# A change to a kernel

A Trainium2 kernel in Tile for eight cores. Each change is traced through the code before it is run; then its result is given, and at the end why.

## The inputs

From the reference program:

~~~python
kernel_name = 'mk_vit_tower_postln_d1_tok_img1024_r4_7b78d6'
~~~

The reference program's inputs, by name, type and shape, before any split over the cores:

~~~text
x: bfloat16 [128, 3, 64, 64]
L0_tok_W1: bfloat16 [768, 256]
L0_tok_b1: bfloat16 [256]
L0_tok_W2: bfloat16 [256, 256]
L0_tok_b2: bfloat16 [256]
L0_attn_mu_x: bfloat16 [256]
L0_attn_Wx1: bfloat16 [160, 256]
L0_attn_Wx2: bfloat16 [256, 160]
L0_attn_x_bias: bfloat16 [5, 256]
L0_attn_Wr: bfloat16 [128, 256]
L0_attn_Wk: bfloat16 [128, 256]
L0_attn_Wv: bfloat16 [256, 256]
L0_attn_Wg: bfloat16 [256, 256]
L0_attn_Ww1: bfloat16 [64, 256]
L0_attn_Ww2: bfloat16 [128, 64]
L0_attn_bw2: bfloat16 [128]
L0_attn_bonus: bfloat16 [4, 32]
L0_attn_ln_w: bfloat16 [64]
L0_attn_ln_b: bfloat16 [64]
L0_attn_Wo: bfloat16 [256, 256]
L0_ffn_w1: bfloat16 [1024, 256]
L0_ffn_conv_w: bfloat16 [1024, 1, 3]
L0_ffn_conv_b: bfloat16 [1024]
L0_ffn_w2: bfloat16 [256, 1024]
~~~

## The kernel

This version passes the check below.

~~~python
import numpy as np
import ml_dtypes
import concourse.bass as bass
from concourse import masks, mybir
from concourse.replica_groups import get_cc_xor_peer_info
FP32 = mybir.dt.float32
BF16 = mybir.dt.bfloat16
FP16 = mybir.dt.float16
INT32 = mybir.dt.int32
ALU = mybir.AluOpType
ACT = mybir.ActivationFunctionType
AX = mybir.AxisListType
ALL = ("core_a", "core_b", "hbm")
RND = 1536.0
def input_shard_spec():
    return {
        "x": (ALL, None, None, None),
        "L0_ffn_w1": (ALL, None),
        "L0_ffn_w2": (None, ALL),
        "L0_ffn_conv_w": (ALL, None, None),
    }
def _consts():
    p = np.arange(128)
    ident = np.eye(128, dtype=np.float32)
    m = np.zeros((128, 352), np.float32)
    for c in range(128):
        i, t = c // 16, c % 16
        lo = 16 * i
        if t < 8:
            us = range(lo + t + 1, lo + 8)
        else:
            us = range(lo + 8, lo + t)
        m[list(us), c] = 1
        b8 = 8 * (c // 8)
        t8 = c % 8
        us = range(c + 1, b8 + 4) if t8 < 4 else range(b8 + 4, c)
        m[list(us), 128 + c] = 1
    for b in range(32):
        a = 4 * b
        m[a + 1, 256 + 3 * b + 0] = 1
        m[a + 2, 256 + 3 * b + 1] = 1
        m[[a + 1, a + 2], 256 + 3 * b + 2] = 1
    s, t = p[:, None], p[None, :]
    maska = ((s // 16) == (t // 16)).astype(np.float32)
    maskb = ((s // 4) == (t // 4)).astype(np.float32)
    blob = np.concatenate([m, maska, maskb], axis=1).astype(ml_dtypes.bfloat16)
    cmat = ident - ((s // 64) == (t // 64)).astype(np.float32) / 64
    id16 = np.eye(128, dtype=np.float16).view(ml_dtypes.bfloat16)
    c256 = (np.eye(256, dtype=np.float32) - 1.0 / 256).reshape(2, 128, 256).transpose(1, 0, 2).reshape(128, 512)
    return np.concatenate([blob, id16, cmat.astype(ml_dtypes.bfloat16), c256.astype(ml_dtypes.bfloat16)], axis=1)
I8 = mybir.dt.int8
def kernel(tc, ins, outs):
    nc = tc.nc
    V, S, T, G = nc.vector, nc.scalar, nc.tensor, nc.gpsimd
    out = outs[0]
    GROUP = [list(range(8))]
    ET = mybir.EngineType
    def W(k):
        return ins[k][tuple(slice(None) for _ in ins[k].shape)]
    blob = nc.inline_tensor(_consts(), name="kconsts")
    with (
        tc.tile_pool(name="cst", bufs=1) as cst,
        tc.tile_pool(name="wk", bufs=2) as wk,
        tc.tile_pool(name="ps", bufs=8, space=bass.MemoryType.PSUM) as psp,
        tc.manual_schedule(engines={ET.PE, ET.Activation, ET.DVE, ET.Pool}),
    ):
        def ps(shape, dt=FP32):
            return psp.tile(shape, dt, name="ps", tag="ps")
        def sb(shape, dt, name):
            return cst.tile(shape, dt, name=name)
        def act(o, i, **kw):
            S.activation(o, i, ACT.Copy, **kw)
        xin = sb([128, 3, 512], BF16, "xin")
        ident_t = sb([128, 128], BF16, "ident_t")
        masks.make_identity(nc, ident_t[:])
        cb2 = sb([128, 864], BF16, "cb2")
        w1t = sb([128, 6, 256], BF16, "w1t")
        fw1 = sb([128, 256], BF16, "fw1")
        fw2 = sb([128, 2, 128], BF16, "fw2")
        cw = sb([128, 3], BF16, "cw")
        w2t = sb([128, 2, 256], BF16, "w2t")
        wx1 = sb([80, 2, 256], BF16, "wx1")
        wx2 = sb([128, 2, 256], BF16, "wx2")
        vec = sb([13, 128], BF16, "vec")
        lnwb = sb([128, 2, 64], BF16, "lnwb")
        cen256 = sb([128, 2, 256], BF16, "cen256")
        eps = sb([128, 1], FP32, "eps")
        nrnd = sb([128, 128], FP16, "nrnd")
        wrk = sb([128, 2, 256], BF16, "wrk")
        ww1 = sb([128, 256], BF16, "ww1")
        ww2 = sb([128, 128], BF16, "ww2")
        ww2T = sb([128, 128], BF16, "ww2T")
        wv = sb([128, 2, 256], BF16, "wv")
        wg = sb([128, 2, 256], BF16, "wg")
        wo = sb([128, 2, 256], BF16, "wo")
        bpad = sb([128, 512], BF16, "bpad")
        cpad = sb([128, 1024], BF16, "cpad")
        z = sb([128, 512], BF16, "z")
        half = sb([128, 256], BF16, "half")
        one = sb([128, 256], BF16, "one")
        onef = sb([128, 128], FP32, "onef")
        nhalf = sb([128, 4], FP32, "nhalf")
        phalf = sb([128, 1], FP32, "phalf")
        xv = W("x").rearrange("b c (q r) w -> (b c q) (r w)", q=8).rearrange("(n p) f -> p n f", p=128)
        for n in range(3):
            nc.sync.dma_start(out=xin[:, n], in_=xv[:, n])
        w1v = W("L0_tok_W1").rearrange("(c p) d -> p c d", p=128)
        nc.sync.dma_start(out=w1t[:, 0:3], in_=w1v[:, 0:3])
        nc.sync.dma_start(out=w1t[:, 3:6], in_=w1v[:, 3:6])
        nc.sync.dma_start(out=fw1[:], in_=W("L0_ffn_w1"))
        nc.sync.dma_start(out=fw2[:], in_=W("L0_ffn_w2").rearrange("(c p) d -> p c d", p=128))
        nc.sync.dma_start(out=wx1[:], in_=W("L0_attn_Wx1").rearrange("(c p) d -> p c d", p=80))
        nc.sync.dma_start(out=w2t[:], in_=W("L0_tok_W2").rearrange("(c p) d -> p c d", p=128))
        nc.sync.dma_start(out=wx2[:, :, 0:160], in_=W("L0_attn_Wx2").rearrange("(c p) d -> p c d", p=128))
        nc.sync.dma_start(out=wrk[:, 0, :], in_=W("L0_attn_Wr"))
        nc.sync.dma_start(out=wrk[:, 1, :], in_=W("L0_attn_Wk"))
        nc.sync.dma_start(out=ww1[0:64, :], in_=W("L0_attn_Ww1"))
        nc.sync.dma_start(out=ww2[:, 0:64], in_=W("L0_attn_Ww2"))
        nc.sync.dma_start(out=cb2[:], in_=blob[:, 0:864])
        nc.sync.dma_start(out=wv[:], in_=W("L0_attn_Wv").rearrange("(c p) d -> p c d", p=128))
        nc.sync.dma_start(out=wg[:], in_=W("L0_attn_Wg").rearrange("(c p) d -> p c d", p=128))
        nc.sync.dma_start(out=wo[:], in_=W("L0_attn_Wo").rearrange("(c p) d -> p c d", p=128))
        for i, k in enumerate(("L0_attn_ln_w", "L0_attn_ln_b")):
            nc.sync.dma_start(out=lnwb[:, i], in_=W(k).unsqueeze(0).to_broadcast([128, 64]))
        nc.sync.dma_start(out=cen256[:].rearrange("p e c -> p (e c)"), in_=blob[:, 864:1376])
        V.memset(z[:], 0.0)
        V.memset(bpad[:], 0.0)
        G.dma_start(out=bpad[0:1, 0:256], in_=W("L0_tok_b1").unsqueeze(0))
        G.dma_start(out=bpad[0:1, 256:512], in_=W("L0_tok_b2").unsqueeze(0))
        G.dma_start(out=vec[0:2, :], in_=W("L0_attn_mu_x").rearrange("(c p) -> c p", p=128))
        G.dma_start(out=vec[2:3, :], in_=W("L0_attn_bonus").rearrange("h k -> (h k)").unsqueeze(0))
        G.dma_start(out=vec[3:13, :], in_=W("L0_attn_x_bias").rearrange("n (h p) -> (n h) p", p=128))
        ident = ident_t[:]
        msel = cb2[:, 0:352]
        maskab = cb2[:, 352:608]
        id16 = cb2[:, 608:736].bitcast(FP16)
        cmat = cb2[:, 736:864]
        asum = sb([128, 2], FP32, "asum")
        easum = sb([128, 8, 2], FP32, "easum")
        wall1 = sb([128, 8, 768], BF16, "wall1")
        wall2 = sb([128, 8, 256], FP16, "wall2")
        ecoll = tc.collective(replica_groups=GROUP, shared_outs=[easum[:]], sems=1)
        ecc = ecoll.__enter__()
        hz = sb([128, 2, 16, 17], BF16, "hz")
        ka1 = sb([128, 256], BF16, "ka1")
        ka2a = sb([128, 256], BF16, "ka2a")
        ka2b = sb([128, 256], BF16, "ka2b")
        ra1 = sb([128, 256], BF16, "ra1")
        ra2 = sb([128, 256], BF16, "ra2")
        kz = sb([128, 1028], BF16, "kz")
        rb = sb([128, 64, 16], BF16, "rb")
        thw = sb([128, 256], BF16, "thw")
        wx1T = sb([128, 2, 256], BF16, "wx1T")
        wx1m = sb([128, 2, 256], BF16, "wx1m")
        V.memset(one[:], 1.0)
        V.memset(half[:], 0.5)
        V.memset(nhalf[:], -0.5)
        V.memset(phalf[:], 0.5)
        V.memset(eps[:], 1e-5)
        V.memset(nrnd[:], -RND)
        V.memset(onef[:], 1.0)
        V.memset(ww2T[:], 0.0)
        V.memset(kz[:], 0.0)
        G.dma_start(out=cw[:], in_=W("L0_ffn_conv_w").rearrange("p o j -> p (o j)"))
        G.dma_start(out=ww2T[64:65, :], in_=W("L0_attn_bw2").unsqueeze(0))
        xqT = sb([128, 2, 3, 2, 128], BF16, "xqT")
        G.memset(hz[:, :, :, 0:1], 0.0)
        def warm(n, cols=512):
            w = ps([128, 512])
            for _ in range(n):
                T.matmul(w[:, 0:cols], lhsT=z[:, 0:128], rhs=z[:, 0:cols], start=True, stop=True)
        xT = sb([128, 4, 384], BF16, "xT")
        xr = sb([128, 3, 4, 128], BF16, "xr")
        warm(4)
        for n in range(3):
            V.tensor_scalar(xr[:, n].rearrange("p g (r w) -> p g r w", r=8),
                            xin[:, n, :].rearrange("p (r g w) -> p g r w", r=8, g=4), 0.5, None, ALU.mult)
        for n in range(3):
            ns = slice(n * 128, (n + 1) * 128)
            if n < 2:
                pt = ps([128, 4, 128], BF16)
                for gw in range(4):
                    T.transpose(pt[:, gw, :], xr[:, n, gw, :], ident)
                if n == 0:
                    act(xT[:, :, ns], pt[:])
                else:
                    V.tensor_copy(xT[:, :, ns], pt[:])
            else:
                for u in range(2):
                    pt = ps([128, 2, 128], BF16)
                    for gw in range(2):
                        T.transpose(pt[:, gw, :], xr[:, n, 2 * u + gw, :], ident)
                    if u == 0:
                        act(xT[:, 0:2, ns], pt[:])
                    else:
                        V.tensor_copy(xT[:, 2:4, ns], pt[:])
        warm(2, 256)
        xTv = xT[:].rearrange("p w (b c g h) -> p c h b g w", b=16, c=3, g=4)
        V.tensor_reduce(asum[:, 0:1], fw1[:], AX.X, ALU.add, apply_absolute_value=True)
        V.tensor_reduce(asum[:, 1:2], fw2[:].rearrange("p a b -> p (a b)"), AX.X, ALU.add, apply_absolute_value=True)
        for t_ in (ww1[64:128, :], ww2[:, 64:128], wx2[:, :, 160:256], thw[:], wx1T[:, :, 160:256], wx1m[:, :, 160:256], ka1[:]):
            V.memset(t_, 0.0)
        (recv,) = ecc.sems
        einc = ecc.remote_dma_broadcast_einops(easum[:], asum[:], remote_sem=recv, repeat="R p f -> S p R f")
        ecc.wait_inc(recv, einc, acquire=[easum[:]])
        ecoll.__exit__(None, None, None)
        G.memset(cpad[:], 0.0)
        G.dma_start(out=cpad[0:1, :], in_=W("L0_ffn_conv_b").unsqueeze(0))
        dg = sb([128, 3, 128], BF16, "dg")
        for j in range(3):
            G.tensor_scalar(dg[:, j, :], ident, cw[:, j:j + 1], 1.0, ALU.mult, ALU.mult)
        G.memset(thw[64:65, :], 1.0)
        G.memset(xqT[:, :, 0].rearrange("p g k (i t) -> p g k i t", t=16)[:, :, :, :, 0:1], 0.0)
        G.memset(xqT[:, :, 2].rearrange("p g k (i t) -> p g k i t", t=16)[:, :, :, :, 15:16], 0.0)
        for t_ in (ra1, ra2, rb):
            G.memset(t_[:], 0.0)
        wcoll = tc.collective(replica_groups=GROUP, shared_outs=[wall1[:], wall2[:]], sems=2)
        wcc = wcoll.__enter__()
        th1 = sb([128, 2, 256], BF16, "th1")
        hs = sb([128, 2, 256], BF16, "hs")
        for d in range(2):
            p1 = ps([128, 256])
            for c in range(3):
                for h2 in range(2):
                    T.matmul(p1[:], lhsT=w1t[:, 2 * c + h2, d * 128:(d + 1) * 128], rhs=xTv[:, c, h2],
                             start=(c == 0 and h2 == 0), stop=False)
            T.matmul(p1[:], lhsT=bpad[:, d * 128:(d + 1) * 128], rhs=half[:], start=False, stop=True)
            S.activation(th1[:, d], p1[:], ACT.Tanh)
            V.scalar_tensor_tensor(hs[:, d], th1[:, d], 1.0, p1[:], ALU.add, ALU.mult)
            if d == 0:
                pv = ps([128, 13], BF16)
                T.transpose(pv[:], vec[:], ident[0:13, 0:13])
                vcol = sb([128, 13], FP32, "vcol")
                omu = sb([128, 2], FP32, "omu")
                V.tensor_copy(vcol[:], pv[:])
                V.tensor_scalar(omu[:], vcol[:, 0:2], -1.0, 1.0, ALU.mult, ALU.add)
        pa = [ps([128, 2, 160], BF16) for _ in range(2)]
        for c in range(2):
            for h in range(2):
                for i in range(2):
                    T.transpose(pa[c][:, h, i * 80:(i + 1) * 80], wx1[:, i, h * 128:(h + 1) * 128], ident[0:80, 0:80])
        for h in range(2):
            act(wx1T[:, h, 0:160], pa[0][:, h, :], scale=omu[:, h:h + 1])
            V.tensor_scalar(wx1m[:, h, 0:160], pa[1][:, h, :], vcol[:, h:h + 1], None, ALU.mult)
        p2 = [ps([128, 256]) for _ in range(2)]
        for e in range(2):
            T.matmul(p2[e][:], lhsT=bpad[:, 256 + e * 128:256 + (e + 1) * 128], rhs=one[:], start=True, stop=False)
        for d in range(2):
            for e in range(2):
                T.matmul(p2[e][:], lhsT=w2t[:, d, e * 128:(e + 1) * 128], rhs=hs[:, d, :], start=False, stop=(d == 1))
        wx2T = sb([128, 256], BF16, "wx2T")
        wx2Tb = sb([128, 256], BF16, "wx2Tb")
        wrkT = sb([128, 2, 2, 128], BF16, "wrkT")
        ww1T = sb([128, 2, 128], BF16, "ww1T")
        wvT = sb([128, 2, 256], BF16, "wvT")
        wgT = sb([128, 2, 256], BF16, "wgT")
        wsh1 = sb([128, 768], BF16, "wsh1")
        wsh2 = sb([128, 256], FP16, "wsh2")
        pb = ps([128, 2, 256], BF16)
        for c in range(2):
            for h in range(2):
                T.transpose(pb[:, c, h * 128:(h + 1) * 128], wx2[:, h, c * 128:(c + 1) * 128], ident)
        pc = ps([128, 1024], BF16)
        for h in range(2):
            T.transpose(pc[:, 512 + h * 128:640 + h * 128], ww1[:, h * 128:(h + 1) * 128], ident)
        T.transpose(pc[:, 768:896], ww2[:], ident)
        for h in range(2):
            for i in range(2):
                o = (h * 2 + i) * 128
                T.transpose(pc[:, o:o + 128], wrk[:, i, h * 128:(h + 1) * 128], ident)
        wm = sb([128, 2], FP32, "wm")
        ws = sb([128, 2], FP32, "ws")
        wd = sb([128, 2], FP32, "wd")
        tq = sb([128, 2, 256], I8, "tq")
        wq = sb([128, 2, 256], BF16, "wq")
        hcur = [hz[:, e, :, 1:17] for e in range(2)]
        hprv = [hz[:, e, :, 0:16] for e in range(2)]
        act(hcur[0], p2[0][:].rearrange("p (i t) -> p i t", t=16))
        V.tensor_copy(hcur[1], p2[1][:].rearrange("p (i t) -> p i t", t=16))
        dT = sb([128, 2, 256], BF16, "dT")
        V.tensor_tensor(dT[:].rearrange("p e (i t) -> p e i t", t=16), hz[:, :, :, 0:16], hz[:, :, :, 1:17], ALU.subtract)
        for t_ in (ka2a, ka2b):
            V.memset(t_[:], 0.0)
        act(wx2T[:], pb[:, 0, :])
        act(ww1T[:].rearrange("p a b -> p (a b)"), pc[:, 512:768])
        act(ww2T[0:64, :], pc[0:64, 768:896])
        xp = sb([128, 2, 256], BF16, "xp")
        def p3(j):
            p = ps([128, 256])
            for h in range(2):
                T.matmul(p[:], lhsT=wx1T[:, h, j * 128:(j + 1) * 128], rhs=hcur[h], start=(h == 0), stop=False)
                T.matmul(p[:], lhsT=wx1m[:, h, j * 128:(j + 1) * 128], rhs=hprv[h], start=False, stop=(h == 1))
            S.activation(xp[:, j, :], p[:], ACT.Tanh)
        dm = sb([128, 5, 2, 256], BF16, "dm")
        def dmix(n, pn):
            for h in range(2):
                V.scalar_tensor_tensor(dm[:, n, h], pn[:, h], vcol[:, 3 + 2 * n + h:4 + 2 * n + h], dT[:, h], ALU.add, ALU.mult)
        def dmix_pool(n, pn):
            mub = wk.tile([128, 2, 256], BF16, name="mub")
            for h in range(2):
                S.activation(mub[:, h], pn[:, h], ACT.Identity, bias=vcol[:, 3 + 2 * n + h:4 + 2 * n + h])
            G.tensor_tensor(dm[:, n], mub[:], dT[:], ALU.mult)
        p3(0)
        V.tensor_copy(wrkT[:].rearrange("p a b c -> p (a b c)"), pc[:, 0:512])
        V.tensor_copy(wx2Tb[:], pb[:, 1, :])
        pm = ps([128, 16])
        T.matmul(pm[:], lhsT=onef[:], rhs=easum[:].rearrange("p r i -> p (r i)"), start=True, stop=True)
        V.tensor_reduce(wm[:], pm[:].rearrange("p (r i) -> p i r", i=2), AX.X, ALU.add)
        V.tensor_scalar(wm[:], wm[:], 1.0 / 262144, 1e-5, ALU.mult, ALU.max)
        V.reciprocal(ws[:], wm[:])
        pwv = ps([128, 2, 256])
        for h in range(2):
            for o in range(2):
                T.matmul(pwv[:, h, o * 128:(o + 1) * 128], lhsT=wv[:, o, h * 128:(h + 1) * 128], rhs=cmat, start=True, stop=True)
        pwg = ps([128, 2, 256], BF16)
        for h in range(2):
            for o in range(2):
                T.transpose(pwg[:, h, o * 128:(o + 1) * 128], wg[:, o, h * 128:(h + 1) * 128], ident)
        act(wvT[:], pwv[:])
        pn = [None] * 5
        for n in (1, 0, 2, 3):
            pn[n] = ps([128, 2, 256])
        for h in range(2):
            for n in (1, 0, 2, 3):
                T.matmul(pn[n][:, h, :], lhsT=wx2T[n * 32:(n + 1) * 32, h * 128:(h + 1) * 128],
                         rhs=xp[n * 32:(n + 1) * 32, 0, :], start=True, stop=True, tile_position=(n * 32, 0))
        dmix(1, pn[1])
        dmix(0, pn[0])
        pw1 = ps([128, 256])
        for h in range(2):
            T.matmul(pw1[:], lhsT=ww1T[:, h, :], rhs=hcur[h], start=(h == 0), stop=False)
        prk = [ps([128, 256]) for _ in range(2)]
        for i in range(2):
            for h in range(2):
                T.matmul(prk[i][:], lhsT=wrkT[:, h, i, :], rhs=hcur[h], start=(h == 0), stop=False)
        for h in range(2):
            T.matmul(pw1[:], lhsT=ww1T[:, h, :], rhs=dm[:, 1, h, :], start=False, stop=(h == 1))
        dmix_pool(3, pn[3])
        G.tensor_scalar(tq[:, 0], fw1[:], ws[:, 0:1], 1.0, ALU.mult, ALU.mult)
        G.tensor_scalar(tq[:, 1], fw2[:].rearrange("p a b -> p (a b)"), ws[:, 1:2], 1.0, ALU.mult, ALU.mult)
        hT = sb([128, 2, 256], BF16, "hT")
        for e in range(2):
            G.tensor_copy(hT[:, e].rearrange("p (i t) -> p i t", t=16), hcur[e])
        act(wgT[:], pwg[:])
        S.activation(thw[0:64, :], pw1[0:64, :], ACT.Tanh)
        p3(1)
        wes = []
        for g in range(2):
            pw = ps([128, 128])
            T.matmul(pw[:], lhsT=thw[:, g * 128:(g + 1) * 128], rhs=ww2T[:], start=True, stop=True)
            wf = wk.tile([128, 128], FP32, name="wf")
            S.activation(wf[:], pw[:], ACT.Exp)
            if g == 0:
                dmix(2, pn[2])
            wb = wk.tile([128, 128], BF16, name="wb")
            V.tensor_scalar(wb[:], wf[:], 1e30, None, ALU.min)
            wes.append(wb)
        rk = sb([128, 2, 256], BF16, "rk")
        for i in range(2):
            for h in range(2):
                T.matmul(prk[i][:], lhsT=wrkT[:, h, i, :], rhs=dm[:, 2 * i, h, :], start=False, stop=(h == 1))
            act(rk[:, i], prk[i][:])
        eD = []
        for g in range(2):
            pd = ps([128, 352])
            T.matmul(pd[:], lhsT=wes[g][:], rhs=msel, start=True, stop=True)
            e = wk.tile([128, 352], BF16, name="eD")
            S.activation(e[:], pd[:], ACT.Exp, scale=-1.0)
            eD.append(e)
        pwo = ps([128, 2, 256])
        for h in range(2):
            for o in range(2):
                T.matmul(pwo[:, h, :], lhsT=wo[:, o, h * 128:(h + 1) * 128], rhs=cen256[:, o, :], start=(o == 0), stop=(o == 1))
        woT = sb([128, 2, 256], BF16, "woT")
        rT4 = rk[:, 0, :].rearrange("p (b t) -> p b t", t=4)
        V.tensor_scalar(rb[:, :, 0:16:5], rT4, vcol[:, 2:3], None, ALU.mult)
        V.tensor_copy(rb[:, :, 1:12:5], rT4[:, :, 1:4])
        G.tensor_copy(kz[:].rearrange("p (j c) -> p j c", j=4)[:, :, 0:256:4], rk[:, 1, :].rearrange("p (b t) -> p t b", t=4))
        V.tensor_scalar(wq[:], tq[:], 1.0, -1.0, ALU.min, ALU.max)
        pn[4] = ps([128, 2, 256])
        for h in range(2):
            T.matmul(pn[4][:, h, :], lhsT=wx2Tb[:, h * 128:(h + 1) * 128], rhs=xp[:, 1, :], start=True, stop=True)
        dmix_pool(4, pn[4])
        tgs = [None] * 2
        vt, sgs, sgTs = [None] * 2, [None] * 2, [None] * 2
        def vproj(g):
            ts = slice(g * 128, (g + 1) * 128)
            pv_ = ps([128, 256])
            for h in range(2):
                T.matmul(pv_[:], lhsT=hT[:, h, ts], rhs=wvT[:, h, :], start=(h == 0), stop=False)
            for h in range(2):
                T.matmul(pv_[:], lhsT=dm[:, 3, h, ts], rhs=wvT[:, h, :], start=False, stop=(h == 1))
            v_ = wk.tile([128, 256], BF16, name="v_")
            act(v_[:], pv_[:])
            vt[g] = v_
        def gproj(g):
            ts = slice(g * 128, (g + 1) * 128)
            pg_ = ps([128, 256])
            for h in range(2):
                T.matmul(pg_[:], lhsT=hT[:, h, ts], rhs=wgT[:, h, :], start=(h == 0), stop=False)
            for h in range(2):
                T.matmul(pg_[:], lhsT=dm[:, 4, h, ts], rhs=wgT[:, h, :], start=False, stop=(h == 1))
            tg = wk.tile([128, 256], BF16, name="tg")
            S.activation(tg[:], pg_[:], ACT.Tanh, scale=0.5)
            zg = pg_
            if g == 1:
                zg = wk.tile([128, 256], BF16, name="zg")
                act(zg[:], pg_[:])
            sg = wk.tile([128, 256], BF16, name="sg")
            sgs[g] = sg
            tgs[g] = (tg, zg)
        def gate(g, eng):
            tg, zg = tgs[g]
            if eng is V:
                V.scalar_tensor_tensor(sgs[g][:], tg[:], 1.0, zg[:], ALU.add, ALU.mult)
            else:
                G.tensor_scalar(tg[:], tg[:], 1.0, 1.0, ALU.add, ALU.mult)
                G.tensor_tensor(sgs[g][:], tg[:], zg[:], ALU.mult)
        def sgt(g):
            p = ps([128, 2, 128], BF16)
            for b in range(2):
                T.transpose(p[:, b, :], sgs[g][:, b * 128:(b + 1) * 128], ident)
            t = wk.tile([128, 2, 128], BF16, name="sgT")
            act(t[:], p[:])
            sgTs[g] = t
        vproj(0)
        i16 = lambda a: a.rearrange("p (i t) -> p i t", t=16)
        i8 = lambda a: a.rearrange("p (i t) -> p i t", t=8)
        def mults(g):
            e = eD[g]
            ts = slice(g * 128, (g + 1) * 128)
            rg, kg = rk[:, 0, ts], rk[:, 1, ts]
            e1, e2 = e[:, 0:128], e[:, 128:256]
            e3 = e[:, 256:352].rearrange("p (b t) -> p b t", t=3)
            bs = slice(g * 32, (g + 1) * 32)
            r4 = rg.rearrange("p (b t) -> p b t", t=4)
            V.tensor_tensor(i16(ka1[:, ts])[:, :, 0:8], i16(e1)[:, :, 0:8], i16(kg)[:, :, 0:8], ALU.mult)
            V.tensor_tensor(i16(ra1[:, ts])[:, :, 8:16], i16(e1)[:, :, 8:16], i16(rg)[:, :, 8:16], ALU.mult)
            V.tensor_tensor(i16(ka2a[:, ts])[:, :, 0:4], i16(e2)[:, :, 0:4], i16(kg)[:, :, 0:4], ALU.mult)
            V.tensor_tensor(i16(ka2b[:, ts])[:, :, 8:12], i16(e2)[:, :, 8:12], i16(kg)[:, :, 8:12], ALU.mult)
            V.tensor_tensor(i8(ra2[:, ts])[:, :, 4:8], i8(e2)[:, :, 4:8], i8(rg)[:, :, 4:8], ALU.mult)
            V.tensor_tensor(rb[:, bs, 2:8:5], r4[:, :, 2:4], e3[:, :, 0:2], ALU.mult)
            V.tensor_tensor(rb[:, bs, 3:4], r4[:, :, 3:4], e3[:, :, 2:3], ALU.mult)
        sABs = [wk.tile([128, 4, 2, 128], BF16, name="sAB") for _ in range(2)]
        def score(g, hd):
            ts = slice(g * 128, (g + 1) * 128)
            bs = slice(g * 32, (g + 1) * 32)
            pAB = ps([128, 2, 128])
            hp = slice(hd * 32, (hd + 1) * 32)
            tp = (hd * 32, 0)
            oA = pAB[:, 0, :]
            T.matmul(oA, lhsT=ka1[hp, ts], rhs=ra1[hp, ts], start=True, stop=False, tile_position=tp, skip_group_check=True)
            T.matmul(i16(oA)[:, :, 4:8], lhsT=ka2a[hp, ts], rhs=i16(ra2[hp, ts])[:, :, 4:8], start=False, stop=False, tile_position=tp, skip_group_check=True)
            T.matmul(i16(oA)[:, :, 12:16], lhsT=ka2b[hp, ts], rhs=i16(ra2[hp, ts])[:, :, 12:16], start=False, stop=True, tile_position=tp, skip_group_check=True)
            oB = pAB[:, 1, :].rearrange("p (b t) -> p b t", t=4)
            for j in range(4):
                T.matmul(oB[:, :, j:4], lhsT=kz[hp, j * 256 + g * 128:j * 256 + g * 128 + 128], rhs=rb[hp, bs, 5 * j:4 * j + 4],
                         start=(j == 0), stop=(j == 3), tile_position=tp, skip_group_check=True)
            return pAB
        mab = maskab.rearrange("p (a t) -> p a t", a=2)
        def mask_dve(g, hd, pAB):
            V.tensor_tensor(sABs[g][:, hd], pAB[:], mab, ALU.mult)
        def mask_pool(g, hd, pAB):
            raw = wk.tile([128, 2, 128], BF16, name="raw", tag="raw", bufs=4)
            act(raw[:], pAB[:])
            G.tensor_tensor(sABs[g][:, hd], raw[:], mab, ALU.mult)
        mults(0)
        mults(1)
        a0 = score(0, 0)
        a1 = score(0, 1)
        a2 = score(0, 2)
        a3 = score(0, 3)
        for k in range(2):
            pj = ps([128, 384])
            T.matmul(pj[:], lhsT=wq[:, 0, k * 128:(k + 1) * 128], rhs=dg[:].rearrange("p a b -> p (a b)"), start=True, stop=True)
            act(wsh1[:, k * 384:(k + 1) * 384], pj[:])
        w1inc = wcc.remote_dma_broadcast_einops(wall1[:], wsh1[:], remote_sem=wcc.sems[0], repeat="R p f -> S p R f")
        pq_ = ps([128, 256])
        for e in range(2):
            T.matmul(pq_[:], lhsT=wq[:, 1, e * 128:(e + 1) * 128], rhs=cen256[:, e, :], start=(e == 0), stop=(e == 1))
        act(wsh2[:], pq_[:])
        w2inc = wcc.remote_dma_broadcast_einops(wall2[:], wsh2[:], remote_sem=wcc.sems[1], repeat="R p f -> S p R f")
        wcc.wait_inc(wcc.sems[0], w1inc, acquire=[wall1[:]])
        wcc.wait_inc(wcc.sems[1], w2inc, acquire=[wall2[:]])
        wcoll.__exit__(None, None, None)
        wjv = wall1[:].rearrange("p r (k j c) -> p k j r c", k=2, j=3)
        vproj(1)
        mask_dve(0, 0, a0)
        mask_dve(0, 1, a1)
        mask_dve(0, 2, a2)
        mask_dve(0, 3, a3)
        b0 = score(1, 0)
        b1 = score(1, 1)
        b3 = score(1, 3)
        b2 = score(1, 2)
        mask_dve(1, 0, b0)
        mask_dve(1, 1, b1)
        mask_pool(1, 2, b2)
        G.tensor_scalar(wd[:], wm[:], 1.0 / 127, 1.0, ALU.mult, ALU.mult)
        pos, rss, G1s = [None] * 2, [None] * 2, [None] * 2
        def ov_(g):
            po = ps([128, 4, 64])
            pos[g] = po
            for hd in range(4):
                vh = vt[g][:, hd * 64:(hd + 1) * 64]
                T.matmul(po[:, hd, :], lhsT=sABs[g][:, hd, 0], rhs=vh, start=True, stop=False)
                T.matmul(po[:, hd, :], lhsT=sABs[g][:, hd, 1], rhs=vh, start=False, stop=True)
            sq = wk.tile([128, 4, 64], BF16, name="sq")
            S.activation(sq[:], po[:], ACT.Square)
            return sq
        def var_(g, sq):
            ss = wk.tile([128, 4], FP32, name="ss")
            V.tensor_reduce(ss[:], sq[:], AX.X, ALU.add)
            V.tensor_scalar(ss[:], ss[:], 1.0 / 64, 1e-5, ALU.mult, ALU.add)
            rs = wk.tile([128, 4], FP32, name="rs")
            G.tensor_tensor(rs[:], ss[:], nhalf[:], ALU.pow)
            rss[g] = rs
        sgwb = [None] * 2
        def sgwb_(g):
            t = wk.tile([128, 2, 4, 64], BF16, name="sgwb")
            V.tensor_tensor(t[:], sgs[g][:].rearrange("p (n d) -> p n d", n=4).unsqueeze(1).to_broadcast([128, 2, 4, 64]),
                            lnwb[:].unsqueeze(2).to_broadcast([128, 2, 4, 64]), ALU.mult)
            sgwb[g] = t
        def g1_(g):
            G1 = wk.tile([128, 4, 64], BF16, name="G1")
            V.tensor_tensor(G1[:], pos[g][:], sgwb[g][:, 0], ALU.mult)
            G1s[g] = G1
        def small(shape=(128, 1), name="s"):
            return wk.tile(list(shape), FP32, name=name)
        def ybase(g, n):
            pts = [ps([128, 512]) for _ in range(n)]
            pys = [t[:, 0:256] for t in pts]
            for py, t in zip(pys, pts):
                warmin(t, 1 - g)
                for e in range(2):
                    T.matmul(py, lhsT=hT[:, e, g * 128:(g + 1) * 128], rhs=cen256[:, e, :], start=(e == 0), stop=False)
            return pys
        def warmin(t, n):
            for _ in range(n):
                T.matmul(t[:], lhsT=z[:, 0:128], rhs=z[:], start=True, stop=True)
        F = [dict(), dict()]
        def up_bias(g, hf, n):
            F[g][hf] = ps([128, 512])
            warmin(F[g][hf], n)
            T.matmul(F[g][hf][:], lhsT=one[:, 0:128], rhs=cpad[:, hf * 512:512 + hf * 512], start=True, stop=False)
        pyTs, yos = [None] * 2, [None] * 2
        def ybias(g):
            pyTs[g] = ps([128, 2, 128])
            for b in range(2):
                T.matmul(pyTs[g][:, b, :], lhsT=sgwb[g][:, 1, 2 * b:2 * b + 2, :], rhs=ident, start=(b == 0), stop=False, skip_group_check=True)
        def ynorm(g):
            yos[g] = wk.tile([128, 256], BF16, name="yo")
            V.tensor_tensor(yos[g][:].rearrange("p (n d) -> p n d", n=4), G1s[g][:],
                            rss[g][:].unsqueeze(2).to_broadcast([128, 4, 64]), ALU.mult)
        def yturn(g):
            pyT = pyTs[g]
            for b in range(2):
                T.matmul(pyT[:, b, :], lhsT=yos[g][:, b * 128:(b + 1) * 128], rhs=ident, start=False, stop=(b == 1), skip_group_check=True)
            yT = wk.tile([128, 2, 128], BF16, name="yT")
            if g == 0:
                V.tensor_copy(yT[:], pyT[:])
            else:
                act(yT[:], pyT[:])
            return yT
        def yout(pys, yT):
            for py in pys:
                for b in range(2):
                    T.matmul(py, lhsT=yT[:, b, :], rhs=woT[:, b, :], start=False, stop=(b == 1))
        mask_dve(1, 3, b3)
        sq0 = ov_(0)
        var_(0, sq0)
        gproj(0)
        act(woT[:], pwo[:], scale=0.5)
        gproj(1)
        gate(0, V)
        sgwb_(0)
        g1_(0)
        sq1 = ov_(1)
        gate(1, G)
        dsq = sb([128, 1], FP32, "dsq")
        S.activation(dsq[:], phalf[:], ACT.Sqrt)
        py0 = ybase(0, 2)
        py1 = ybase(1, 1)
        ybias(0)
        ynorm(0)
        var_(1, sq1)
        yT0 = yturn(0)
        up_bias(0, 0, 2)
        yout(py0, yT0)
        sgwb_(1)
        g1_(1)
        ybias(1)
        h1s = []
        A = [{}, {}]
        def ln_stats(g, py):
            jk = wk.tile([128, 256], BF16, name="jk")
            ss = small(name="ss1")
            S.activation(jk[:], py[0], ACT.Square, scale=1.0 / 16, accum_out=ss[:])
            sd = small(name="sd")
            S.activation(sd[:], ss[:], ACT.Sqrt, bias=eps[:])
            A[g].update(sd=sd, py=py)
        def ln_max(g):
            cm = small(name="cm")
            V.tensor_reduce(cm[:], A[g]["py"][-1], AX.X, ALU.max, apply_absolute_value=True)
            A[g]["cm"] = cm
        def ln_quant(g):
            a_ = A[g]
            t1 = small(name="t1")
            V.tensor_scalar(t1[:], a_["sd"][:], 1e-5, a_["cm"][:], ALU.mult, ALU.max)
            r1 = small(name="r1")
            V.reciprocal(r1[:], a_["sd"][:])
            rq = small(name="rq")
            V.reciprocal(rq[:], t1[:])
            dq = small(name="dq")
            V.tensor_scalar(dq[:], t1[:], r1[:], wd[:, 0:1], ALU.mult, ALU.mult)
            q = wk.tile([128, 256], I8, name="q256")
            V.tensor_scalar(q[:], a_["py"][-1], rq[:], 127.0, ALU.mult, ALU.mult)
            xq = wk.tile([128, 256], BF16, name="xq")
            V.tensor_scalar(xq[:], q[:], dq[:], None, ALU.mult)
            a_["xq"] = xq
            a_["r1"] = r1
        def ln_h1(g):
            h1 = small((128, 256), "h1")
            act(h1[:], A[g]["py"][0], scale=A[g]["r1"][:])
            h1s.append(h1)
        def ln_taps(g):
            xq = A[g]["xq"]
            px = [ps([128, 2, 128], BF16) for _ in range(2)]
            for c in range(2):
                for k in range(2):
                    T.transpose(px[c][:, k, :], xq[:, k * 128:(k + 1) * 128], ident)
            act(xqT[:, g, 1], px[0][:])
            pxi = px[1][:].rearrange("p k (i t) -> p (k i) t", t=16)
            xqi = [xqT[:, g, j].rearrange("p k (i t) -> p (k i) t", t=16) for j in range(3)]
            V.tensor_copy(xqi[0][:, :, 1:16], pxi[:, :, 0:15])
            V.tensor_copy(xqi[2][:, :, 0:15], pxi[:, :, 1:16])
        ln_stats(0, py0)
        ln_max(0)
        up_bias(0, 1, 2)
        up_bias(1, 0, 1)
        ln_quant(0)
        ynorm(1)
        ln_h1(0)
        ln_taps(0)
        yT1 = yturn(1)
        every = [sb([128, 8, 256], BF16, "every%d" % g) for g in range(2)]
        fcoll = tc.collective(replica_groups=GROUP, shared_outs=[every[0][:], every[1][:]], sems=2)
        fcc = fcoll.__enter__()
        def up(g, hf, js=(1, 0, 2), ks=(0, 1)):
            for j in js:
                for k in ks:
                    T.matmul(F[g][hf][:], lhsT=xqT[:, g, j, k, :], rhs=wjv[:, k, j, 4 * hf:4 * hf + 4, :],
                             start=False, stop=(j == 2 and k == 1))
        def silu(g, t, lo, n):
            S.activation(F[g]["a"][:, lo:lo + n], t, ACT.Silu)
        def amax(g, c, lo, n):
            V.tensor_reduce(F[g]["am"][:, c:c + 1], F[g]["a"][:, lo:lo + n], AX.X, ALU.max, apply_absolute_value=True)
            if c == 1:
                F[g]["m2"] = small(name="m2")
                V.tensor_scalar(F[g]["m2"][:], F[g]["am"][:, 0:1], F[g]["am"][:, 1:2], 1e-5, ALU.max, ALU.max)
        def quant(g):
            a, am = F[g]["a"], F[g]["am"]
            dqr = small(name="dqr")
            V.tensor_scalar(dqr[:], am[:, 2:3], F[g]["m2"][:], 1.0 / 127, ALU.max, ALU.mult)
            q2 = wk.tile([128, 1024], FP16, name="q1024")
            sl = [slice(c * 512, (c + 1) * 512) for c in range(2)]
            qs2 = small(name="qs2")
            V.reciprocal(qs2[:], dqr[:])
            for c in range(2):
                V.tensor_scalar(q2[:, sl[c]], a[:, sl[c]], qs2[:], RND, ALU.mult, ALU.add)
            if g == 0:
                for c in range(2):
                    V.tensor_scalar(q2[:, sl[c]], q2[:, sl[c]], RND + 127, RND - 128, ALU.min, ALU.max)
            F[g].update(q2=q2, dqr=dqr, qT=wk.tile([128, 8, 128], FP16, name="qT"))
        def dequant(g, dqr):
            dq2 = small(name="dq2")
            G.tensor_tensor(dq2[:], dqr[:], wm[:, 1:2], ALU.mult)
            F[g]["dq2"] = dq2
        def qtr4(g, c4):
            pt = ps([128, 4, 128], FP16)
            for c in range(4):
                T.transpose(pt[:, c, :], F[g]["q2"][:, (c4 * 4 + c) * 128:(c4 * 4 + c + 1) * 128], id16)
            o = F[g]["qT"][:, c4 * 4:c4 * 4 + 4]
            if g == 0:
                act(o, pt[:], bias=-RND)
            else:
                V.tensor_scalar(o, pt[:], RND + 127, RND - 128, ALU.min, ALU.max)
        def down_base(g, cs):
            if cs[0] == 0:
                F[g]["pf"] = ps([128, 256])
            for c in cs:
                T.matmul(F[g]["pf"][:], lhsT=nrnd[:], rhs=wall2[:, c, :], start=(c == 0), stop=False)
        def down(g, first):
            if first:
                F[g]["pf"] = ps([128, 256])
            for c in range(8):
                T.matmul(F[g]["pf"][:], lhsT=F[g]["qT"][:, c, :], rhs=wall2[:, c, :], start=(first and c == 0), stop=(c == 7))
        fos = [None, None]
        def ln2_sum(g):
            y2 = small((128, 256), "y2")
            V.scalar_tensor_tensor(y2[:], F[g]["pf"][:], F[g]["dq2"][:], h1s[g][:], ALU.mult, ALU.add)
            F[g]["y2"] = y2
        def ln2_sd(g):
            jk = wk.tile([128, 256], BF16, name="jk")
            ss = small(name="ss1")
            S.activation(jk[:], F[g]["y2"][:], ACT.Square, scale=1.0 / 16, accum_out=ss[:])
            F[g]["sd2"] = small(name="sd2")
            S.activation(F[g]["sd2"][:], ss[:], ACT.Sqrt, bias=eps[:])
        def ln2_r(g):
            F[g]["r2"] = small(name="r2")
            V.reciprocal(F[g]["r2"][:], F[g]["sd2"][:])
        def ln2_out(g):
            fo = wk.tile([128, 256], BF16, name="fo")
            if g == 0:
                act(fo[:], F[g]["y2"][:], scale=F[g]["r2"][:])
            else:
                V.tensor_scalar(fo[:], F[g]["y2"][:], F[g]["r2"][:], None, ALU.mult)
            fos[g] = fo
        for g in range(2):
            F[g]["a"] = wk.tile([128, 1024], BF16, name="a")
            F[g]["am"] = small((128, 4), "am4")
        def up11(c, js=(1, 0, 2)):
            t = F[1]["t"][c]
            for j in js:
                for k in range(2):
                    T.matmul(t[:], lhsT=xqT[:, 1, j, k, :], rhs=wjv[:, k, j, 4 + 2 * c:6 + 2 * c, :], start=False, stop=(j == 2 and k == 1))
        up(0, 0, js=(1,))
        yout(py1, yT1)
        ln_stats(1, py1)
        ln_max(1)
        ln_quant(1)
        dsl = sb([128, 1], FP32, "dsl")
        S.activation(dsl[:], phalf[:], ACT.Silu)
        F[1]["t"] = [ps([128, 256])]
        up(0, 0, js=(0, 2))
        silu(0, F[0][0][:], 0, 512)
        up(0, 1, js=(1, 0))
        up(0, 1, js=(2,), ks=(0,))
        ln_taps(1)
        ln_h1(1)
        amax(0, 0, 0, 512)
        up(0, 1, js=(2,), ks=(1,))
        F[1]["t"].append(ps([128, 256]))
        for c in range(2):
            T.matmul(F[1]["t"][c][:], lhsT=one[:, 0:128], rhs=cpad[:, 512 + 256 * c:768 + 256 * c], start=True, stop=False)
        silu(0, F[0][1][:, 0:256], 512, 256)
        silu(0, F[0][1][:, 256:512], 768, 256)
        amax(0, 1, 512, 256)
        amax(0, 2, 768, 256)
        quant(0)
        up(1, 0)
        silu(1, F[1][0][:], 0, 512)
        up11(0)
        silu(1, F[1]["t"][0][:], 512, 256)
        up11(1)
        silu(1, F[1]["t"][1][:], 768, 256)
        amax(1, 0, 0, 512)
        amax(1, 1, 512, 256)
        amax(1, 2, 768, 256)
        qtr4(0, 0)
        qtr4(0, 1)
        dequant(0, F[0]["dqr"])
        quant(1)
        down_base(1, (0, 1, 2, 3))
        down(0, True)
        dsq2 = sb([128, 1], FP32, "dsq2")
        S.activation(dsq2[:], phalf[:], ACT.Sqrt)
        ln2_sum(0)
        qtr4(1, 0)
        qtr4(1, 1)
        ln2_sd(0)
        dequant(1, F[1]["dqr"])
        ln2_r(0)
        ln2_out(0)
        down_base(1, (4, 5, 6, 7))
        down(1, False)
        ln2_sum(1)
        ln2_sd(1)
        ln2_r(1)
        ln2_out(1)
        ov = out.rearrange("b l d -> (b l) d").rearrange("(r g p) d -> p g r d", r=8, g=2)
        for arm in tc.SwitchCoreId([ET.Pool, ET.SP], n=256):
            r = arm.logical % 8
            if r:
                to = get_cc_xor_peer_info(arm.logical, r, node_id_4=arm.node_id_4)
                for g in range(2):
                    fcc.remote_dma(every[g][:, r, :], fos[g][:], remote_sem=fcc.sems[g], pid=to.peer_pid,
                                   routing_id=to.peer_routing_id, dma_engine_mask=to.peer_dma_mask)
            else:
                inc = sum(bin(get_cc_xor_peer_info(arm.logical + o, o, node_id_4=arm.node_id_4).peer_dma_mask).count("1")
                          for o in range(1, 8))
                fcc.wait_entry_barrier(synchronizes=[every[0][:], every[1][:]])
                for g in range(2):
                    nc.sync.dma_start(out=ov[:, g, 0], in_=fos[g][:])
                for g in range(2):
                    fcc.wait_inc(fcc.sems[g], inc, acquire=[every[g][:]])
                    nc.sync.dma_start(out=ov[:, g, 1:8], in_=every[g][:, 1:8])
        fcoll.__exit__(None, None, None)
~~~

## The check

Each version is built for the chip and then run in the instruction-level simulator with its race detector on. The run must end, and the outputs must be finite and agree with the reference within bounds. A version can fail by a data race, a semaphore race, a deadlock, NaN or inf, wrong values, a read of memory that it has not written, or a refusal by the build. The simulator fills memory that was never written with NaN and refuses most reads of bytes that still belong to an earlier tile. Tile gives a tile its slot at its first write; tiles of one tag take their slots in the order in which the code first writes them, while other ready work may be reordered; a deadlock over slots is found when the kernel is built. The race detector takes semaphore waits and drains, with what follows from them, as order. Queue order serves between TensorE's matmuls and transposes, except in the row-tile case below; on another engine it does not order a compute instruction's write after an earlier compute instruction's read, whatever the distance. It also counts as data races, when nothing orders them, two engines on one PSUM bank and 32-partition quadrant, reads included; two matmuls from different row tiles of one tiling mode into one bank and quadrant; and two Pool instructions in which different Q7 cores both read or both write the same 16 partitions, the cores being counted from each operand's start partition. A wait on an engine's compute instruction covers its earlier compute instructions. Most reads of SBUF or PSUM bytes last written under another tensor's name are refused, padding included.

## Change 1, to the kernel above

~~~diff
--- before.py
+++ after.py
@@ -506,14 +506,13 @@
                 T.matmul(po[:, hd, :], lhsT=sABs[g][:, hd, 0], rhs=vh, start=True, stop=False)
                 T.matmul(po[:, hd, :], lhsT=sABs[g][:, hd, 1], rhs=vh, start=False, stop=True)
             sq = wk.tile([128, 4, 64], BF16, name="sq")
-            S.activation(sq[:], po[:], ACT.Square)
+            S.activation(sq[:], po[:], ACT.Square, scale=0.125)
             return sq
         def var_(g, sq):
             ss = wk.tile([128, 4], FP32, name="ss")
             V.tensor_reduce(ss[:], sq[:], AX.X, ALU.add)
-            V.tensor_scalar(ss[:], ss[:], 1.0 / 64, 1e-5, ALU.mult, ALU.add)
             rs = wk.tile([128, 4], FP32, name="rs")
-            G.tensor_tensor(rs[:], ss[:], nhalf[:], ALU.pow)
+            G.tensor_scalar(rs[:], ss[:], 1e-5, -0.5, ALU.add, ALU.pow)
             rss[g] = rs
         sgwb = [None] * 2
         def sgwb_(g):
@@ -585,7 +584,7 @@
         ynorm(0)
         var_(1, sq1)
         yT0 = yturn(0)
-        up_bias(0, 0, 2)
+        up_bias(0, 0, 1)
         yout(py0, yT0)
         sgwb_(1)
         g1_(1)
@@ -609,10 +608,10 @@
             V.tensor_scalar(t1[:], a_["sd"][:], 1e-5, a_["cm"][:], ALU.mult, ALU.max)
             r1 = small(name="r1")
             V.reciprocal(r1[:], a_["sd"][:])
+            dq = small(name="dq")
+            G.tensor_scalar(dq[:], t1[:], r1[:], wd[:, 0:1], ALU.mult, ALU.mult)
             rq = small(name="rq")
             V.reciprocal(rq[:], t1[:])
-            dq = small(name="dq")
-            V.tensor_scalar(dq[:], t1[:], r1[:], wd[:, 0:1], ALU.mult, ALU.mult)
             q = wk.tile([128, 256], I8, name="q256")
             V.tensor_scalar(q[:], a_["py"][-1], rq[:], 127.0, ALU.mult, ALU.mult)
             xq = wk.tile([128, 256], BF16, name="xq")
@@ -620,8 +619,10 @@
             a_["xq"] = xq
             a_["r1"] = r1
         def ln_h1(g):
+            r1w = small(name="r1w")
+            G.tensor_tensor(r1w[:], A[g]["r1"][:], ws[:, 1:2], ALU.mult)
             h1 = small((128, 256), "h1")
-            act(h1[:], A[g]["py"][0], scale=A[g]["r1"][:])
+            act(h1[:], A[g]["py"][0], scale=r1w[:])
             h1s.append(h1)
         def ln_taps(g):
             xq = A[g]["xq"]
@@ -671,11 +672,17 @@
             if g == 0:
                 for c in range(2):
                     V.tensor_scalar(q2[:, sl[c]], q2[:, sl[c]], RND + 127, RND - 128, ALU.min, ALU.max)
-            F[g].update(q2=q2, dqr=dqr, qT=wk.tile([128, 8, 128], FP16, name="qT"))
-        def dequant(g, dqr):
-            dq2 = small(name="dq2")
-            G.tensor_tensor(dq2[:], dqr[:], wm[:, 1:2], ALU.mult)
-            F[g]["dq2"] = dq2
+            F[g].update(q2=q2, qs2=qs2, qT=wk.tile([128, 8, 128], FP16, name="qT"))
+        def resid(g):
+            hb = wk.tile([128, 256], BF16, name="hb")
+            G.tensor_scalar(hb[:], h1s[g][:], F[g]["qs2"][:], 1.0, ALU.mult, ALU.mult)
+            rdq = small(name="rdq")
+            G.tensor_tensor(rdq[:], F[g]["qs2"][:], ws[:, 1:2], ALU.mult)
+            eb = small(name="eb")
+            G.tensor_scalar(eb[:], rdq[:], rdq[:], 1e-5, ALU.mult, ALU.mult)
+            F[g].update(hb=hb, eb=eb)
+        def rmm(g):
+            T.matmul(F[g]["pf"][:], lhsT=ident, rhs=F[g]["hb"][:], start=False, stop=False)
         def qtr4(g, c4):
             pt = ps([128, 4, 128], FP16)
             for c in range(4):
@@ -694,27 +701,25 @@
             if first:
                 F[g]["pf"] = ps([128, 256])
             for c in range(8):
+                if c == 7:
+                    rmm(g)
                 T.matmul(F[g]["pf"][:], lhsT=F[g]["qT"][:, c, :], rhs=wall2[:, c, :], start=(first and c == 0), stop=(c == 7))
         fos = [None, None]
-        def ln2_sum(g):
-            y2 = small((128, 256), "y2")
-            V.scalar_tensor_tensor(y2[:], F[g]["pf"][:], F[g]["dq2"][:], h1s[g][:], ALU.mult, ALU.add)
-            F[g]["y2"] = y2
         def ln2_sd(g):
             jk = wk.tile([128, 256], BF16, name="jk")
             ss = small(name="ss1")
-            S.activation(jk[:], F[g]["y2"][:], ACT.Square, scale=1.0 / 16, accum_out=ss[:])
+            S.activation(jk[:], F[g]["pf"][:], ACT.Square, scale=1.0 / 16, accum_out=ss[:])
             F[g]["sd2"] = small(name="sd2")
-            S.activation(F[g]["sd2"][:], ss[:], ACT.Sqrt, bias=eps[:])
+            S.activation(F[g]["sd2"][:], ss[:], ACT.Sqrt, bias=F[g]["eb"][:])
         def ln2_r(g):
             F[g]["r2"] = small(name="r2")
             V.reciprocal(F[g]["r2"][:], F[g]["sd2"][:])
         def ln2_out(g):
             fo = wk.tile([128, 256], BF16, name="fo")
             if g == 0:
-                act(fo[:], F[g]["y2"][:], scale=F[g]["r2"][:])
+                act(fo[:], F[g]["pf"][:], scale=F[g]["r2"][:])
             else:
-                V.tensor_scalar(fo[:], F[g]["y2"][:], F[g]["r2"][:], None, ALU.mult)
+                V.tensor_scalar(fo[:], F[g]["pf"][:], F[g]["r2"][:], None, ALU.mult)
             fos[g] = fo
         for g in range(2):
             F[g]["a"] = wk.tile([128, 1024], BF16, name="a")
@@ -759,22 +764,21 @@
         amax(1, 2, 768, 256)
         qtr4(0, 0)
         qtr4(0, 1)
-        dequant(0, F[0]["dqr"])
+        resid(0)
         quant(1)
         down_base(1, (0, 1, 2, 3))
         down(0, True)
         dsq2 = sb([128, 1], FP32, "dsq2")
         S.activation(dsq2[:], phalf[:], ACT.Sqrt)
-        ln2_sum(0)
+        down_base(1, (4, 5))
         qtr4(1, 0)
+        ln2_sd(0)
         qtr4(1, 1)
-        ln2_sd(0)
-        dequant(1, F[1]["dqr"])
+        resid(1)
         ln2_r(0)
         ln2_out(0)
-        down_base(1, (4, 5, 6, 7))
+        down_base(1, (6, 7))
         down(1, False)
-        ln2_sum(1)
         ln2_sd(1)
         ln2_r(1)
         ln2_out(1)
~~~

### Trace

**Step 1, the diff in order.**
- `ov_`/`var_`: the Square gains `scale=0.125`. The DVE scaling of `ss` goes. `rs` becomes a Pool `tensor_scalar` with add then pow, and `nhalf` loses its reader.
- `up_bias(0, 0, 1)`: one warming matmul fewer into `F[0][0]`.
- `ln_quant`: `dq` moves from DVE to Pool, ahead of `rq`.
- `ln_h1`: new tag `r1w`; `h1` is now also scaled by `ws[:, 1:2]`.
- `quant`: exports `qs2` instead of `dqr`; `dequant` becomes `resid` (tags `hb`, `rdq`, `eb`), and `rmm` is added.
- `down`: `rmm(g)` is inserted before chunk 7.
- `ln2_sum` and tag `y2` are removed; `ln2_sd` and `ln2_out` read PSUM `pf`, with bias `eb`.
- Tail: `down_base(1, ...)` is split 4/2/2, and `ln2_sd(0)` moves between the two `qtr4(1, ...)`.

**Step 2, the head norm.** Old: rs = (sum(po²)/64 + 1e-5)^-0.5. New: (0.125·po)² = po²/64, so the reduced `ss` is already the mean, and `1e-5, -0.5, ALU.add, ALU.pow` gives the same value. The power of two costs no rounding in the bf16 `sq`. `ss` is written by `V.tensor_reduce` before Pool reads it, and both are [128, 4] in SBUF. Is pow legal on Pool as the second op of a `tensor_scalar`? The old line ran pow on Pool as a `tensor_tensor`, and the form with two immediate ops occurs on Pool in `gate`. The Trainium skill does not say which Pool form accepts pow, so some doubt stays here.

**Step 3, `up_bias`.** `warmin(F[0][0], 1)` writes zeros with start and stop, and the bias matmul then has `start=True`. The values do not depend on the warm count, and the bank still gets its first write here.

**Step 4, `ln_quant`.** `G.tensor_scalar(dq[:], t1[:], r1[:], wd[:, 0:1], ALU.mult, ALU.mult)` has two pointer scalars, both FP32 [128, 1], which meets the same-dtype rule that the Trainium skill's DVE scalar-operand page gives for VectorE. All operands are in SBUF. `t1` and `r1` are written by DVE in earlier lines. `wd` is written by Pool after `mask_pool(1, 2, b2)`, well before, and with start partition 0 on both sides each Q7 core reads what it wrote itself. Could there be a cycle? DVE runs t1, r1, rq, q, then `xq`, which waits for `dq`. Pool's `dq` needs only t1, r1, wd and its earlier queue (`gate(1, G)`, `rs`), all traced earlier. No loop forms. `t1` has two slots and two calls, so a longer read by Pool delays no third tile.

**Step 5, `ln_h1`.** `r1w = r1 * ws[:, 1:2]`. `A[g]["r1"]` is set in `ln_quant(g)`: `ln_quant(0)` precedes `ln_h1(0)`, and `ln_quant(1)` precedes `ln_h1(1)`. `ws` was written by `V.reciprocal(ws[:], wm[:])` and is never overwritten (bufs=1, single write). So `h1` = y·r1/wm1. Does another reader expect the unscaled `h1`? The only old reader was `ln2_sum`, which is removed; the only new one is `resid`. `xq` does not use `h1`. `py[0]` is now released only after Pool's `r1w`, which depends on nothing later.

**Step 6, the algebra.** Write D = dqr·wm1. Old: y2 = pf·D + h, output y2/sqrt(mean(y2²)+1e-5). New: `qs2` = 1/dqr, so `hb` = (h/wm1)/dqr = h/D, and pf' = pf + h/D = y2/D. `rdq` = qs2·ws1 = 1/D, and `eb` = rdq·rdq·1e-5 = 1e-5/D². Then sd2 = sqrt(mean(pf'²) + 1e-5/D²) = (old sd)/D, and pf'/sd2 equals the old output. With `scale=1.0 / 16`, the accumulated square over 256 columns is the mean. D is positive, because `wm` and `m2` are clamped to 1e-5.

Does bf16 hurt? `hb` rounds h/D to a relative 2^-9 or so, the same order as the bf16 `fo`. The range of bf16 holds even large 1/D. The sum is fp32 in PSUM.

**Step 7, the PSUM group.** For g=0: c=0 has `start=True`, c=1..6 accumulate, at c=7 `rmm` adds ident.T @ hb = hb (K=128, M=128, N=256, `start=False, stop=False`), then chunk 7 has `stop=True`. For g=1: `down_base(1, (0,1,2,3))` allocates and starts at c=0, then (4,5), then (6,7). All eight subtract RND, and `down(1, False)` adds chunks 0..7 with `rmm` before the last. No chunk is lost or doubled by the split. The two groups lie in different tiles, hence different banks, so the one `first_mm` cannot clear the other's bits. Each matmul has matching operand types: fp16 with fp16, or bf16 `ident` with bf16 `hb`.

**Step 8, names before use.** `resid(0)` comes after `quant(0)` and `ln_h1(0)` and before `down(0, True)`. `resid(1)` comes after `quant(1)` and `ln_h1(1)` and before `down(1, False)`. `h1s` is appended in order 0, 1. `eb` exists before each `ln2_sd`. `F[g]["dqr"]` and `dq2` have no reader left.

**Step 9, slots.** `pf` of g=0 now lives until `ln2_out(0)`, across both `qtr4(1, ...)`. Does the tag run out? First writes at the end run: t0, t1, qtr4(0,0), qtr4(0,1), pf1, pf0, qtr4(1,0), qtr4(1,1). That makes eight, and none follows. When the last two are written, t0 and t1 need only the silus, and the first two transposes only ACT copies, all earlier in the code. The eighth can take a slot from before t0, such as a `px` of `ln_taps(1)`, already read. So no wait depends on `ln2_out(0)`. SBUF: `y2` (1024 B times 2) goes, `hb` (512 B times 2) and a few small tags come, a net fall.

**Step 10, engines on `pf`.** `pf0` is written by PE, then read by ACT in `ln2_sd(0)` and `ln2_out(0)`. `pf1` is read by ACT, then by DVE in `ln2_out(1)`, which needs `r2` from `sd2` from `ss`, so the DVE read comes after the Square. Neither touches PSUM through Pool: `resid` reads only `h1`, `qs2`, `ws` and `rdq`, all in SBUF. The new Pool operands all start at partition 0, so among them no two Q7 cores meet on one 16-partition group. Pool's `resid(1)` waits for DVE's `quant(1)`, which does not wait for Pool.

**Step 11, weighing.** The rewrite is consistent: the residual is scaled by 1/D, epsilon by 1/D², and the output is unchanged by the common factor. The riskiest new access is the late read of `pf0` by ACT, closed by the slot count and by the `stop=(c == 7)` matmul that it depends on. The remaining doubt is the Pool pow form of step 2, which would be a build refusal. The forecast is a pass.

Verdict before the run: it passes the check (chance of passing: 85 in 100).

### Result

The version was refused by the build.

~~~text
AssertionError: tensor_scalar on nc.gpsimd: op0=add and op1=pow must each be one of bypass, add, subtract, mult, max, min, is_equal, is_gt, is_ge, is_le, is_lt, the Pool engine's TENSOR_SCALAR op set (neuron-cc: NCC_IXCG966 "Instruction engine check failed (Pool)"; a bit-vector op pair is a Vector-engine-only form there, NCC_IBIR766). not_equal and the bit-vector ops run on nc.vector.tensor_scalar; divide, pow, mod and abs_max on neither engine's tensor_scalar
~~~

## Trying a fix

The message refuses a `tensor_scalar` on `nc.gpsimd` with op0=add and op1=pow: pow is outside the Pool set it lists. The only such line is the one change 1 puts in `var_`, `G.tensor_scalar(rs[:], ss[:], 1e-5, -0.5, ALU.add, ALU.pow)`. Step 2 left this as a doubt, and `gate` does not settle it, since it uses only add and mult. The message bars pow from VectorE's `tensor_scalar` too, so moving the line there is no cure. The repair can add 1e-5 with a listed pair and take the power by the `tensor_tensor` with `nhalf` of the passing version. Both can stay on Pool, which keeps the scaling off VectorE as the change intended. The other Pool `tensor_scalar` lines that it adds, for `dq`, `hb` and `eb`, use mult and mult.

~~~diff
--- before.py
+++ after.py
@@ -513,5 +513,6 @@
             V.tensor_reduce(ss[:], sq[:], AX.X, ALU.add)
             rs = wk.tile([128, 4], FP32, name="rs")
-            G.tensor_scalar(rs[:], ss[:], 1e-5, -0.5, ALU.add, ALU.pow)
+            G.tensor_scalar(ss[:], ss[:], 1e-5, 1.0, ALU.add, ALU.mult)
+            G.tensor_tensor(rs[:], ss[:], nhalf[:], ALU.pow)
             rss[g] = rs
         sgwb = [None] * 2
~~~

Add with mult is in the listed set, and the pow form is the one that passed before. The values match the old norm, because `scale=0.125` supplies the division by 64. The in-place write of `ss` starts at partition 0 throughout, so each Q7 core meets only its own partitions; no tile is added. The main risk is a later fault that the refusal hid, in the `rmm` group or the longer life of `pf`; the slot order leaves room. Chance of passing: 86 in 100.

The patched version passed the check.

The pass confirms that the build accepts both Pool forms and that the split norm agrees with the reference within bounds; the patched version was not run on a chip. The patch cures the fault: the build refusal is gone because no refused form is left. It gives up only the single Pool instruction for epsilon and power, which become two. The epsilon add could instead go back to a VectorE `tensor_scalar`.

## Why change 1 failed

The deciding rule comes from the message: an op accepted in one instruction form is not thereby accepted in another. The build tests the pair of ops of a Pool `tensor_scalar` against that form's own set, and it does so before any program exists. Before the change these lines were protected because epsilon was added by a VectorE `tensor_scalar` with mult and add, and the power was a Pool `tensor_tensor` whose exponent came from `nhalf`.

On a chip. The build refuses this version, so no program exists and nothing reaches a chip.

The trace in hindsight. Step 2 found the right line and asked the right question, "Is pow legal on Pool as the second op of a `tensor_scalar`?", but left it as "some doubt" and supported the form with two unlike precedents: the `tensor_tensor` pow, and the `gate` `tensor_scalar`, whose ops are `ALU.add, ALU.mult`. Neither shows `pow` in a `tensor_scalar`. Step 11 then named the refusal as the remaining doubt and still forecast a pass.

The printed code gave a warning, not a proof: the only `pow` in the passing kernel is a `tensor_tensor` against a constant tile, `nhalf`, filled with -0.5 just to carry the exponent. Every Pool `tensor_scalar` there uses only add and mult. The algebra of steps 2 and 6 is borne out, within the check's bounds, by the patched version, which keeps the scaled Square and the rescaled residual. Step 9 counts the eight last first writes correctly. Step 10 says that DVE's `quant(1)` does not wait for Pool. Taken with indirect waits that is false: `quant(1)` reads what follows from `xq`, which waits for the Pool `dq` of step 4. It waits for nothing in `resid`, so no loop forms.

To carry over. When a change moves an ALU op to another instruction form or another engine, check that exact op in that form on that engine; here `pow` is accepted in Pool's `tensor_tensor` and, by the message, refused in the `tensor_scalar` of both Pool and VectorE. A constant tile that exists only to hold a scalar exponent is a hint that the scalar form may not be available.
